# Step counts for the interleaved convolution taps, and an earlier schedule for the FFN weight |w| sums on ACT and SP

A Trainium2 kernel in raw Bass, reviewed for correctness before it was run.

## The reference

~~~python
import numpy as np
import jax
import jax.numpy as jnp
def _softmax(x, axis=-1):
    return jax.nn.softmax(x, axis=axis)
def _gelu(x):
    return jax.nn.gelu(x, approximate=True)
def _silu(x):
    return jax.nn.silu(x)
def _sigmoid(x):
    return jax.nn.sigmoid(x)
def _layernorm(x, axis=-1, eps=1e-05):
    m = jnp.mean(x, axis=axis, keepdims=True)
    v = jnp.var(x, axis=axis, keepdims=True)
    return (x - m) / jnp.sqrt(v + eps)
def _scatter_add(tgt, idx, src, axis=0):
    return tgt.at[idx].add(src)
def _segment_sum(src, seg, n):
    return jax.ops.segment_sum(src, seg, n)
kernel_name = 'mk_seq_postln_d1_jaxref_r4_87d275'
def setup_inputs(seed: int=0):
    np.random.seed(seed)
    _w = jnp.asarray
    def _L0_attn_setup():
        import jax, jax.numpy as jnp
        import numpy as np
        D_MODEL = 512
        D_STATE = 64
        D_CONV = 4
        EXPAND = 2
        D_HEAD = 128
        NGROUPS = 1
        CHUNK = 64
        D_INNER = EXPAND * D_MODEL
        NHEADS = D_INNER // D_HEAD
        CONV_DIM = D_INNER + 2 * NGROUPS * D_STATE
        D_IN_PROJ = 2 * D_INNER + 2 * NGROUPS * D_STATE + NHEADS
        BATCH, SEQLEN = (2, 1024)
        EPS = 1e-05
        def _segsum_exp(dA):
            L = dA.shape[-1]
            cum = jnp.cumsum(dA, axis=-1)
            seg = cum[..., :, None] - cum[..., None, :]
            mask = jnp.tril(jnp.ones((L, L), bool))
            return jnp.where(mask, jnp.exp(jnp.where(mask, seg, 0.0)), 0.0)
        def _ssd(x, dt, A, Bm, Cm, D):
            b, l, h, p = x.shape
            g, n = (Bm.shape[2], Bm.shape[3])
            nc = l // CHUNK
            hpg = h // g
            xr = x.reshape(b, nc, CHUNK, h, p)
            dtr = dt.reshape(b, nc, CHUNK, h)
            Bh = jnp.repeat(Bm.reshape(b, nc, CHUNK, g, n), hpg, axis=3)
            Ch = jnp.repeat(Cm.reshape(b, nc, CHUNK, g, n), hpg, axis=3)
            dA = jnp.moveaxis(dtr * A, -1, -2)
            xdt = xr * dtr[..., None]
            Lmat = _segsum_exp(dA)
            Y_diag = jnp.einsum('bcshn,bczhn,bchsz,bczhp->bcshp', Ch, Bh, Lmat, xdt)
            cum = jnp.cumsum(dA, axis=-1)
            decay_states = jnp.exp(cum[..., -1:] - cum)
            states = jnp.einsum('bczhn,bchz,bczhp->bchpn', Bh, decay_states, xdt)
            chunk_decay = jnp.exp(cum[..., -1])
            def step(carry, inp):
                s, dec = inp
                return (carry * dec[..., None, None] + s, carry)
            init = jnp.zeros((b, h, p, n), x.dtype)
            _, prev_states = jax.lax.scan(step, init, (jnp.moveaxis(states, 1, 0), jnp.moveaxis(chunk_decay, 1, 0)))
            prev_states = jnp.moveaxis(prev_states, 0, 1)
            Y_off = jnp.einsum('bcshn,bchpn,bchs->bcshp', Ch, prev_states, jnp.exp(cum))
            y = (Y_diag + Y_off).reshape(b, l, h, p)
            return y + x * D[None, None, :, None]
        def _forward(u, W_in, conv_w, conv_b, dt_bias, A_log, D, norm_w, W_out):
            b, l, _ = u.shape
            zxbcdt = jnp.einsum('bld,ed->ble', u, W_in)
            z = zxbcdt[..., :D_INNER]
            xBC = zxbcdt[..., D_INNER:D_INNER + CONV_DIM]
            dt = jax.nn.softplus(zxbcdt[..., -NHEADS:] + dt_bias)
            xp = jnp.pad(xBC, ((0, 0), (D_CONV - 1, 0), (0, 0)))
            xconv = conv_b
            for k in range(D_CONV):
                xconv = xconv + xp[:, k:k + l, :] * conv_w[:, k]
            xBC = jax.nn.silu(xconv)
            x = xBC[..., :D_INNER].reshape(b, l, NHEADS, D_HEAD)
            Bm = xBC[..., D_INNER:D_INNER + NGROUPS * D_STATE].reshape(b, l, NGROUPS, D_STATE)
            Cm = xBC[..., D_INNER + NGROUPS * D_STATE:].reshape(b, l, NGROUPS, D_STATE)
            A = -jnp.exp(A_log)
            y = _ssd(x, dt, A, Bm, Cm, D).reshape(b, l, D_INNER)
            yg = y * jax.nn.silu(z)
            var = jnp.mean(yg * yg, axis=-1, keepdims=True)
            yn = yg * jax.lax.rsqrt(var + EPS) * norm_w
            return jnp.einsum('ble,de->bld', yn, W_out)
        key = jax.random.key(seed)
        ks = jax.random.split(key, 8)
        u = jax.random.normal(ks[0], (BATCH, SEQLEN, D_MODEL), jnp.float32)
        W_in = jax.random.normal(ks[1], (D_IN_PROJ, D_MODEL), jnp.float32) * D_MODEL ** (-0.5)
        conv_w = jax.random.normal(ks[2], (CONV_DIM, D_CONV), jnp.float32) * 0.2
        conv_b = jnp.zeros((CONV_DIM,), jnp.float32)
        dt = jnp.exp(jax.random.uniform(ks[3], (NHEADS,)) * (np.log(0.1) - np.log(0.001)) + np.log(0.001))
        dt_bias = dt + jnp.log(-jnp.expm1(-dt))
        A_log = jnp.log(jax.random.uniform(ks[4], (NHEADS,), minval=1.0, maxval=16.0))
        D = jnp.ones((NHEADS,), jnp.float32)
        norm_w = jnp.ones((D_INNER,), jnp.float32)
        W_out = jax.random.normal(ks[5], (D_MODEL, D_INNER), jnp.float32) * D_INNER ** (-0.5)
        return dict(u=u, W_in=W_in, conv_w=conv_w, conv_b=conv_b, dt_bias=dt_bias, A_log=A_log, D=D, norm_w=norm_w, W_out=W_out)
    _L0_attn_in = _L0_attn_setup()
    def _L0_ffn_setup():
        import jax, jax.numpy as jnp
        import numpy as np
        D_MODEL = 512
        D_EXPERT = 2048
        EPS = 1e-08
        def ternary_quant(w):
            scale = jnp.mean(jnp.abs(w)) + EPS
            q = jnp.clip(jnp.round(w / scale), -1.0, 1.0) * scale
            return w + jax.lax.stop_gradient(q - w)
        key = jax.random.key(seed)
        k_x, k_up, k_gate, k_down = jax.random.split(key, 4)
        std_in = 1.0 / np.sqrt(D_MODEL)
        std_exp = 1.0 / np.sqrt(D_EXPERT)
        return {'x': jax.random.normal(k_x, (4, 512, D_MODEL), dtype=jnp.float32), 'W_up': jax.random.normal(k_up, (D_EXPERT, D_MODEL), dtype=jnp.float32) * std_in, 'W_gate': jax.random.normal(k_gate, (D_EXPERT, D_MODEL), dtype=jnp.float32) * std_in, 'W_down': jax.random.normal(k_down, (D_MODEL, D_EXPERT), dtype=jnp.float32) * std_exp}
    _L0_ffn_in = _L0_ffn_setup()
    _d = {'L0_attn_u': _L0_attn_in['u'], 'L0_attn_W_in': _L0_attn_in['W_in'], 'L0_attn_conv_w': _L0_attn_in['conv_w'], 'L0_attn_conv_b': _L0_attn_in['conv_b'], 'L0_attn_dt_bias': _L0_attn_in['dt_bias'], 'L0_attn_A_log': _L0_attn_in['A_log'], 'L0_attn_D': _L0_attn_in['D'], 'L0_attn_norm_w': _L0_attn_in['norm_w'], 'L0_attn_W_out': _L0_attn_in['W_out'], 'L0_ffn_W_up': _L0_ffn_in['W_up'], 'L0_ffn_W_gate': _L0_ffn_in['W_gate'], 'L0_ffn_W_down': _L0_ffn_in['W_down']}
    _x0 = _d['L0_attn_u']
    _d['L0_attn_u'] = jax.random.normal(jax.random.fold_in(jax.random.key(seed), 1), (2, 2048, 512), dtype=_x0.dtype)
    del _x0
    return _d
def reference(L0_attn_u, L0_attn_W_in, L0_attn_conv_w, L0_attn_conv_b, L0_attn_dt_bias, L0_attn_A_log, L0_attn_D, L0_attn_norm_w, L0_attn_W_out, L0_ffn_W_up, L0_ffn_W_gate, L0_ffn_W_down):
    def _L0_attn_ref(u, W_in, conv_w, conv_b, dt_bias, A_log, D, norm_w, W_out):
        import jax, jax.numpy as jnp
        import numpy as np
        D_MODEL = 512
        D_STATE = 64
        D_CONV = 4
        EXPAND = 2
        D_HEAD = 128
        NGROUPS = 1
        CHUNK = 64
        D_INNER = EXPAND * D_MODEL
        NHEADS = D_INNER // D_HEAD
        CONV_DIM = D_INNER + 2 * NGROUPS * D_STATE
        D_IN_PROJ = 2 * D_INNER + 2 * NGROUPS * D_STATE + NHEADS
        BATCH, SEQLEN = (2, 1024)
        EPS = 1e-05
        def _segsum_exp(dA):
            L = dA.shape[-1]
            cum = jnp.cumsum(dA, axis=-1)
            seg = cum[..., :, None] - cum[..., None, :]
            mask = jnp.tril(jnp.ones((L, L), bool))
            return jnp.where(mask, jnp.exp(jnp.where(mask, seg, 0.0)), 0.0)
        def _ssd(x, dt, A, Bm, Cm, D):
            b, l, h, p = x.shape
            g, n = (Bm.shape[2], Bm.shape[3])
            nc = l // CHUNK
            hpg = h // g
            xr = x.reshape(b, nc, CHUNK, h, p)
            dtr = dt.reshape(b, nc, CHUNK, h)
            Bh = jnp.repeat(Bm.reshape(b, nc, CHUNK, g, n), hpg, axis=3)
            Ch = jnp.repeat(Cm.reshape(b, nc, CHUNK, g, n), hpg, axis=3)
            dA = jnp.moveaxis(dtr * A, -1, -2)
            xdt = xr * dtr[..., None]
            Lmat = _segsum_exp(dA)
            Y_diag = jnp.einsum('bcshn,bczhn,bchsz,bczhp->bcshp', Ch, Bh, Lmat, xdt)
            cum = jnp.cumsum(dA, axis=-1)
            decay_states = jnp.exp(cum[..., -1:] - cum)
            states = jnp.einsum('bczhn,bchz,bczhp->bchpn', Bh, decay_states, xdt)
            chunk_decay = jnp.exp(cum[..., -1])
            def step(carry, inp):
                s, dec = inp
                return (carry * dec[..., None, None] + s, carry)
            init = jnp.zeros((b, h, p, n), x.dtype)
            _, prev_states = jax.lax.scan(step, init, (jnp.moveaxis(states, 1, 0), jnp.moveaxis(chunk_decay, 1, 0)))
            prev_states = jnp.moveaxis(prev_states, 0, 1)
            Y_off = jnp.einsum('bcshn,bchpn,bchs->bcshp', Ch, prev_states, jnp.exp(cum))
            y = (Y_diag + Y_off).reshape(b, l, h, p)
            return y + x * D[None, None, :, None]
        def _forward(u, W_in, conv_w, conv_b, dt_bias, A_log, D, norm_w, W_out):
            b, l, _ = u.shape
            zxbcdt = jnp.einsum('bld,ed->ble', u, W_in)
            z = zxbcdt[..., :D_INNER]
            xBC = zxbcdt[..., D_INNER:D_INNER + CONV_DIM]
            dt = jax.nn.softplus(zxbcdt[..., -NHEADS:] + dt_bias)
            xp = jnp.pad(xBC, ((0, 0), (D_CONV - 1, 0), (0, 0)))
            xconv = conv_b
            for k in range(D_CONV):
                xconv = xconv + xp[:, k:k + l, :] * conv_w[:, k]
            xBC = jax.nn.silu(xconv)
            x = xBC[..., :D_INNER].reshape(b, l, NHEADS, D_HEAD)
            Bm = xBC[..., D_INNER:D_INNER + NGROUPS * D_STATE].reshape(b, l, NGROUPS, D_STATE)
            Cm = xBC[..., D_INNER + NGROUPS * D_STATE:].reshape(b, l, NGROUPS, D_STATE)
            A = -jnp.exp(A_log)
            y = _ssd(x, dt, A, Bm, Cm, D).reshape(b, l, D_INNER)
            yg = y * jax.nn.silu(z)
            var = jnp.mean(yg * yg, axis=-1, keepdims=True)
            yn = yg * jax.lax.rsqrt(var + EPS) * norm_w
            return jnp.einsum('ble,de->bld', yn, W_out)
        return _forward(u, W_in, conv_w, conv_b, dt_bias, A_log, D, norm_w, W_out)
    def _L0_ffn_ref(x, W_up, W_gate, W_down):
        import jax, jax.numpy as jnp
        import numpy as np
        D_MODEL = 512
        D_EXPERT = 2048
        EPS = 1e-08
        def ternary_quant(w):
            scale = jnp.mean(jnp.abs(w)) + EPS
            q = jnp.clip(jnp.round(w / scale), -1.0, 1.0) * scale
            return w + jax.lax.stop_gradient(q - w)
        wu = ternary_quant(W_up)
        wg = ternary_quant(W_gate)
        wd = ternary_quant(W_down)
        up = jnp.einsum('bsd,ed->bse', x, wu)
        gate = jnp.einsum('bsd,ed->bse', x, wg)
        hidden = jax.nn.silu(up) * gate
        return jnp.einsum('bse,de->bsd', hidden, wd)
    x = L0_attn_u
    x = _layernorm(x + _L0_attn_ref(x, L0_attn_W_in, L0_attn_conv_w, L0_attn_conv_b, L0_attn_dt_bias, L0_attn_A_log, L0_attn_D, L0_attn_norm_w, L0_attn_W_out), axis=-1)
    x = _layernorm(x + _L0_ffn_ref(x, L0_ffn_W_up, L0_ffn_W_gate, L0_ffn_W_down), axis=-1)
    return x
_drawn_inputs = setup_inputs
def setup_inputs(seed=0):
    import zlib
    import numpy as np
    out = dict(_drawn_inputs(seed))
    spreads = {'L0_attn_conv_b': (0.0, 0.1), 'L0_attn_D': (1.0, 0.2), 'L0_attn_norm_w': (1.0, 0.2)}
    factors = {}
    for name, (base, spread) in spreads.items():
        noise = np.random.default_rng([zlib.crc32(name.encode()), seed]).standard_normal(out[name].shape)
        drawn = base * np.exp(spread * noise) if base else spread * noise
        out[name] = jnp.asarray(drawn.astype(out[name].dtype))
    for name, factor in factors.items():
        out[name] = (out[name] * factor).astype(out[name].dtype)
    return out
~~~

## The kernel before

This version failed with a data race:

~~~text
RaceCondition: Single-core race (core 0)
READ(s_xact_57) without proper synchronization with prior op WRITE(s_xact_57) which is DVE instruction #46, but this READ is only synchronized with DVE instructions through #45.
Prior Instruction I-12569 : DVE TensorScalarPtr wait:S[tap_step]>=4 out=[dt.float32@s_xact_57_set+256:[[2048, 128], [1, 256]]] in=[dt.float32@s_xpre_62_set+778:[[1295, 128], [1, 256]], dt.float32@s_pm_91_set+389:[[461, 128], [1, 1]], dt.float32@s_xact_57_set+256:[[2048, 128], [1, 256]]] op0=AluOpType.mult reverse0=False op1=AluOpType.add reverse1=False apply_transpose=False is_tensor_scalar_addr=False is_scalar_tensor_tensor=True is_tensor_tensor_scan=False negate_second_output=False  update:S[tap_step]++1
Current Instruction I-12572 : DVE TensorScalarPtr out=[dt.float32@s_xact_57_set+256:[[2048, 128], [1, 256]]] in=[dt.float32@s_xpre_62_set+779:[[1295, 128], [1, 256]], dt.float32@s_pm_91_set+390:[[461, 128], [1, 1]], dt.float32@s_xact_57_set+256:[[2048, 128], [1, 256]]] op0=AluOpType.mult reverse0=False op1=AluOpType.add reverse1=False apply_transpose=False is_tensor_scalar_addr=False is_scalar_tensor_tensor=True is_tensor_tensor_scan=False negate_second_output=False  update:S[taps]++1
~~~

Parts that the change does not touch are left out, as marked.

~~~python
class Waits:
    def __init__(self, eng):
        self.eng, self.had = eng, {}
    def wait_ge(self, sem, v):
        if v > self.had.get(id(sem), 0):
            self.had[id(sem)] = v
            self.eng.wait_ge(sem, v)
def build_program(nc, uT, un, win, wdt_d, wout, wffn, par, out):
    import concourse.mybir as mybir
    from contextlib import ExitStack
    F32, F32R, BF16 = mybir.dt.float32, mybir.dt.float32r, mybir.dt.bfloat16
    ALU, AF, AX = mybir.AluOpType, mybir.ActivationFunctionType, mybir.AxisListType.X
    mult, add, sub = ALU.mult, ALU.add, ALU.subtract
    ctx = ExitStack()
    NG, NCH = 16, 32
    base = 16512
    top = [0]
    def sb(name, shape, dt=F32, offset=None):
        size = 2 if dt == BF16 else 4
        for s in shape[1:]:
            size *= s
        size = (size + 31) // 32 * 32
# ... lines 23 to 26 left out
    NJ = 17
# ... lines 28 to 68 left out
    NP = 384 + 36 + 9 + 8 + 24
# ... lines 70 to 91 left out
    ps = [ctx.enter_context(nc.psum_tensor("ps%d" % i, [128, 512], F32)) for i in range(8)]
    IPB, MISC = ps[0:3], ps[3]
    B0, B2, B3 = ps[4:6], ps[6], ps[7]
    UB, GB, DB = (ps[0], ps[2]), (ps[1], ps[3]), ps[4:8]
    x1d = nc.dram_tensor("x1_scratch", [4096, 512], F32, kind="Internal").ap()
    ctd = nc.dram_tensor("ct_scratch", [16, 16, 128], F32, kind="Internal").ap()
    def sem(name):
        return ctx.enter_context(nc.semaphore(name))
# ... lines 100 to 109 left out
    s_ip, s_ipe, s_halo, s_tap3, s_taps, s_silc = sem("ip"), sem("ipe"), sem("halo"), sem("tapthree"), sem("taps"), sem("silc")
    s_tap = sem("tap_step")
    s_DT, s_dte, s_dtT, s_dtr, s_neg = sem("DT"), sem("dte"), sem("dtT"), sem("dtr"), sem("neg")
    s_spexp, s_sp, s_dA, s_CUM = sem("spexp"), sem("sp_step"), sem("dA"), sem("CUM")
# ... lines 114 to 119 left out
    s_ve, s_rs1, s_x1 = sem("ve"), sem("rs1"), sem("x1")
    s_wabs, s_wtot, s_WT, s_scl, s_thr = sem("wabs"), sem("wtot"), sem("WT"), sem("scl"), sem("thr")
    s_lt, s_tern = sem("lt"), sem("tern")
    s_T1, s_x1h, s_x1l = sem("T1"), sem("x1h"), sem("x1l")
# ... lines 124 to 126 left out
    ORDER = [16] + list(range(8, 16)) + list(range(0, 8))
    DVE_LO = [16, 8, 9, 10, 11]
    WHI_ORDER = [16, 8, 9, 10, 12, 11, 13, 14, 15, 1, 0, 2, 3, 4, 7, 6, 5]
    POOL_LO = [12, 13, 14, 0, 15, 1, 2, 3, 7, 6, 5, 4]
    WOHI_ORDER = [2, 0, 4, 6, 3, 1, 5, 7]
    WOLO_ORDER = [0, 4, 3, 2, 1, 6, 5, 7]
    IP_TILES = [[16], [8, 9], [10, 11], [12, 13], [14, 15], [0, 1], [2, 3], [4, 5], [6, 7]]
# ... lines 134 to 141 left out
    def program_pe(e):
# ... lines 143 to 180 left out
        def CUM(n):
            DA = sc16[:, 7, :]
# ... lines 183 to 284 left out
        def free_bank(g, j, mi):
            E = 16 * g + j
# ... lines 287 to 311 left out
        def down(g, j):
            E = 16 * g + j
# ... lines 314 to 375 left out
    def program_act(e):
# ... lines 377 to 388 left out
        def f_uhi(n):
            w.wait_ge(d_u, 16 * (n + 1))
            w.wait_ge(s_ip, 9 * n)
            e.activation(uhi[:], uraw[:], AF.Copy).then_inc(s_uhi, 1)
        def f_zs(n, q):
            k = 5 + q
            w.wait_ge(s_ip, 9 * n + k + 1)
            w.wait_ge(s_gate[0], 2 * n)
            w.wait_ge(s_gate[1], 2 * n)
            e.activation(zs[:, 2 * q:2 * q + 2, :].rearrange("p a t -> p (a t)"),
                         IPB[(9 * n + k) % 3][:], AF.Silu).then_inc(s_ipe, 1)
        def f_xe(n, k):
            nt = 1 if k == 0 else 2
            s0 = 4 if k == 0 else 2 * (k % 2)
            w.wait_ge(s_ip, 9 * n + k + 1)
            if k == 0:
                w.wait_ge(s_taps, 5 * n - 4)
            elif k >= 3:
                w.wait_ge(s_taps, 5 * n + k - 1)
            else:
                w.wait_ge(s_taps, 5 * n + k - 2)
            e.activation(xpre[:, s0:s0 + nt, 3:259],
                         IPB[(9 * n + k) % 3][:, 0:256 * nt].rearrange("p (a t) -> p a t", a=nt),
                         AF.Copy).then_inc(s_ipe, 1)
        def f_silc(n, k):
            w.wait_ge(s_taps, 5 * n + k + 1)
            if k == 0:
                w.wait_ge(s_G, n)
                e.activation(bt[:, :], bcacc[0:64, :], AF.Silu)
                if n >= 2:
                    w.wait_ge(s_Cexp, n_mixed(2 * n - 3))
                e.activation(cd[0:64, n % 2, :], bcacc[64:128, :], AF.Silu)
                e.activation(cd[64:128, n % 2, :], bcacc[64:128, :], AF.Silu).then_inc(s_silc, 1)
            else:
                f0 = 2 * (k - 1)
                e.activation(xact[:, f0:f0 + 2, :], xact[:, f0:f0 + 2, :], AF.Silu).then_inc(s_silc, 1)
        def f_spexp(n):
            w.wait_ge(s_neg, n + 1)
            e.activation(sc16[:, 2, :], sc16[:, 1, :], AF.Exp).then_inc(s_spexp, 1)
        def f_xTe(c, half):
            w.wait_ge(s_TR[half], c + 1)
            if c >= 3:
                w.wait_ge(s_Y, c - 2)
                w.wait_ge(s_xw, c - 2)
            e.activation(xT[:, c % 3, 4 * half:4 * half + 4, :].rearrange("p h s -> p (h s)"),
                         B0[half][:], AF.Copy).then_inc(s_xTe[half], 1)
        def f_seg(c):
            n, odd, m2 = c // 2, c % 2, c % 2
            w.wait_ge(d_bc[m2], bc_n(c))
            w.wait_ge(s_cum, n + 1)
            if c >= 2:
                w.wait_ge(s_Y, c - 1)
                w.wait_ge(s_sqsum, c - 1)
            for h in range(8):
                o = e.activation(mm[:, m2, h, :], bcx[:, m2, h, :], AF.Relu,
                                 bias=cum[:, n % 2, 8 * odd + h:8 * odd + h + 1], scale=-1.0)
            o.then_inc(s_seg, 1)
        def f_E(c):
            m2 = c % 2
            w.wait_ge(s_seg, c + 1)
            e.activation(mm[:, m2, :, :], mm[:, m2, :, :], AF.Exp, scale=-1.0).then_inc(s_E, 1)
            if not fresh(c):
                if c >= 2:
                    w.wait_ge(s_Y, c - 1)
                for a in range(2):
                    r = slice(64 * a, 64 * a + 64)
                    o = e.activation(cx[r, m2, :, :], bcx[r, m2, 4 * a:4 * a + 4, :], AF.Exp)
                o.then_inc(s_expbc, 1)
        def f_dec(c):
            n, odd, m2 = c // 2, c % 2, c % 2
            g, h16 = n % 2, slice(8 * odd, 8 * odd + 8)
            w.wait_ge(s_dd, c + 1)
            if not fresh(c):
                if c > 4:
                    w.wait_ge(s_Sd, n_mixed(c - 4))
                for a in range(2):
                    r = slice(64 * a, 64 * a + 64)
                    e.activation(dct[r, g, odd, :], bcx[r, m2, 4 * a:4 * a + 4, 127], AF.Exp)
            e.activation(ddt[:, g, h16], ddt[:, g, h16], AF.Exp).then_inc(s_dec, 1)
        def f_ygh(c):
            w.wait_ge(s_gate[0], c + 1)
            w.wait_ge(s_gate[1], c + 1)
            e.activation(ygh[:], ygr[:], AF.Copy).then_inc(s_ygh, 1)
        def f_sq(c):
            w.wait_ge(s_gate[0], c + 1)
            w.wait_ge(s_gate[1], c + 1)
            e.activation(mm[:, c % 2, :, :], ygr[:], AF.Square).then_inc(s_sq, 1)
        def wabs(i):
            if i >= 48:
                return
            w.wait_ge(d_ws, 16 * (i + 1))
            e.activation(wst[:], wst[:], AF.Abs, accum_out=wsum[:, i:i + 1]).then_inc(s_wabs, 1)
        def f_x1h(g, k):
            bank = (UB, GB)[k % 2][k // 2]
            w.wait_ge(s_T1, 4 * g + (k + 1 if g else (2, 1, 3, 4)[k]))
            if g == 0:
                w.wait_ge(s_DT, NG)
                w.wait_ge(s_ip, 9 * NG)
                w.wait_ge(s_taps, 5 * NG)
            elif g == 1:
                w.wait_ge(s_OP, NCH)
                w.wait_ge(s_sqsum, NCH)
                w.wait_ge(s_ST, NCH - 1)
            else:
                w.wait_ge(s_gt, 16 * (g - 1))
            e.activation(x1h[g % 2][:, k, :], bank[:], AF.Copy).then_inc(s_x1h, 1)
        def f_sil(g, j):
            E = 16 * g + j
            w.wait_ge(s_up, E + 1)
            w.wait_ge(s_thr, 1)
            if E >= 2:
                w.wait_ge(s_h, E - 1)
            else:
                w.wait_ge(s_Y, NCH)
            e.activation(sil[:, E % 2, :], UB[parity(j)][:], AF.Silu, scale=wsc[:, 4:5]).then_inc(s_sil, 1)
        def f_hh(g, j):
            E = 16 * g + j
            w.wait_ge(s_h, E + 1)
            if E >= 3:
                g3, j3 = (E - 3) // 16, (E - 3) % 16
                w.wait_ge(s_down, 15 * g3 + min(j3, 14) + 1)
                if j3 == 15:
                    w.wait_ge(s_D, 4 * g3 + 4)
            else:
                w.wait_ge(s_Y, NCH)
            e.activation(hh[:, E % 3, :], hf[:, E % 2, :], AF.Copy).then_inc(s_hh, 1)
        f_uhi(0); split_in(16); split_in(8); expA(); split_in(9); split_in(10); f_xe(0, 0); split_in(12)
        split_in(11); f_spexp(0); split_in(13); split_in(14); f_xe(0, 1); split_in(15); split_in(1); split_in(0)
        f_xe(0, 2); split_in(2); split_in(3); split_in(4); f_silc(0, 0); wabs(0); split_in(7); split_in(6)
        split_out(2); f_silc(0, 1); f_xe(0, 3); f_xe(0, 4); split_out(0); split_in(5); f_zs(0, 0)
        f_seg(0); f_silc(0, 2); f_zs(0, 1); f_silc(0, 3); split_out(4); split_out(6); wabs(1)
        f_zs(0, 2); f_uhi(1); f_silc(0, 4); f_zs(0, 3); f_spexp(1); f_E(0); f_xTe(0, 0); f_xTe(0, 1); f_xe(1, 0)
        split_out(3); f_xe(1, 1); f_dec(0); f_xTe(1, 0); f_dec(1); f_seg(1); f_xe(1, 2)
        split_out(1); split_out(5); f_xTe(1, 1); f_E(1); f_silc(1, 0); f_ygh(0); f_sq(0); wabs(2)
        split_out(7); f_silc(1, 1); f_xe(1, 3); f_silc(1, 2); f_xe(1, 4); f_seg(2); f_silc(1, 3); f_sq(1)
        wabs(3); f_ygh(1); f_zs(1, 0); f_silc(1, 4); f_zs(1, 1); f_zs(1, 2); f_xTe(2, 0); f_xTe(2, 1); f_seg(3)
        for n in range(2, NG):
            c = 2 * n - 2
            f_zs(n - 1, 3); f_xTe(c + 1, 1); f_uhi(n); f_E(c); f_E(c + 1); f_xe(n, 0); f_spexp(n); f_dec(c)
            f_xTe(c + 1, 0); f_dec(c + 1); f_xe(n, 1); wabs(3 * n - 2); f_silc(n, 0); f_xe(n, 2); f_ygh(c)
            f_sq(c); f_xe(n, 3); f_silc(n, 1); wabs(3 * n - 1); f_xe(n, 4); f_silc(n, 2); f_seg(c + 2)
            f_silc(n, 3); f_sq(c + 1); wabs(3 * n); f_ygh(c + 1); f_silc(n, 4); f_zs(n, 0); f_zs(n, 1); f_zs(n, 2)
            if n == NG - 1:
                wabs(46); wabs(47); f_dec(c + 2); f_E(c + 2)
            f_xTe(c + 2, 0); f_xTe(c + 2, 1); f_seg(c + 3)
        c = NCH - 2
        f_zs(NG - 1, 3); f_xTe(c + 1, 1); f_E(c + 1); f_xTe(c + 1, 0); f_sq(c); f_x1h(0, 0); f_ygh(c)
        f_x1h(0, 1); f_x1h(0, 3); f_x1h(0, 2); f_sil(0, 0); f_sq(c + 1); f_sil(0, 1); f_ygh(c + 1)
        f_hh(0, 0); f_hh(0, 1); f_sil(0, 2); f_sil(0, 3); f_hh(0, 2); f_hh(0, 3)
        for g in range(8):
            for j in range(16):
                if g == 0 and j < 4:
                    continue
                f_sil(g, j); f_hh(g, j)
                if g < 7 and j in (9, 11):
                    f_x1h(g + 1, j - 9); f_x1h(g + 1, j - 8)
    def program_dve(e):
        w = Waits(e)
        taps_done = [0]
        sp_done = [0]
        def split_in(j):
            w.wait_ge(s_whi, WHI_ORDER.index(j) + 1)
            e.tensor_tensor(wlo[:, j, :, :], wlr[:, j, :, :], whi[:, j, :, :].bitcast(F32), sub).then_inc(s_wlo, 1)
        def split_out(k):
            w.wait_ge(s_wohi, WOHI_ORDER.index(k) + 1)
            e.scalar_tensor_tensor(wolo[:, k, :], wolr[:, k, :], normw[:, k:k + 1], wohi[:, k, :].bitcast(F32),
                                   mult, sub).then_inc(s_wolo, 1)
        def setup():
            w.wait_ge(s_expA, 1)
            e.tensor_scalar(negA[:], negA[:], -1.0, None, mult)
            e.tensor_copy(dtb[:, 0:8], p24[:, 16:24])
            e.tensor_copy(dtb[:, 8:16], p24[:, 16:24]).then_inc(s_negA, 1)
        def skip_diag():
            w.wait_ge(d_par, 16)
            for h in range(8):
                o = e.tensor_scalar(di[:, h, :], ident, p24[:, 8 + h:9 + h], None, mult)
            o.then_inc(s_di, 1)
        def f_ulo(n):
            w.wait_ge(s_uhi, n + 1)
            e.tensor_tensor(ulo[:], uraw[:], uhi[:].bitcast(F32), sub).then_inc(s_ulo, 1)
        def f_taps(n, k):
            nt = 1 if k == 0 else 2
            s0 = 4 if k == 0 else 2 * (k % 2)
            f0 = 8 if k == 0 else 2 * (k - 1)
            w.wait_ge(s_halo, 5 * n + k + 1)
            w.wait_ge(s_tap3, 5 * n + k + 1)
            for tap in range(3):
                for i in range(nt):
                    f = f0 + i
                    dst = bcacc[:] if k == 0 else xact[:, f, :]
                    if tap:
                        w.wait_ge(s_tap, taps_done[0] - nt + 1)
                    o = e.scalar_tensor_tensor(dst, xpre[:, s0 + i, tap:tap + 256], convw[:, f, tap:tap + 1], dst,
                                               mult, add)
                    if tap < 2:
                        taps_done[0] += 1
                        o.then_inc(s_tap, 1)
            o.then_inc(s_taps, 1)
        def f_dte(n):
            w.wait_ge(s_DT, n + 1)
            w.wait_ge(s_dtT, n)
            w.wait_ge(d_ct, 16 * n)
            e.tensor_copy(dts[:], MISC[:, 0:256]).then_inc(s_dte, 1)
        def sp(o):
            sp_done[0] += 1
            o.then_inc(s_sp, 1)
        def f_dtr(n):
            X, NEG = sc16[:, 0, :], sc16[:, 1, :]
            w.wait_ge(s_dtT, n + 1)
            if n:
                w.wait_ge(s_CUM, n)
            else:
                w.wait_ge(s_negA, 1)
            sp(e.tensor_reduce(X, MISC[:, 0:256].rearrange("p (c k h) -> p c h k", c=2, k=4)[:, :, 0:8, :], AX, add))
            w.wait_ge(s_sp, sp_done[0])
            sp(e.tensor_tensor(X, X, dtb[:], add))
            w.wait_ge(s_sp, sp_done[0])
            sp(e.tensor_scalar(NEG, X, 0.0, None, ALU.min))
            w.wait_ge(s_sp, sp_done[0])
            e.scalar_tensor_tensor(NEG, NEG, 2.0, X, mult, sub).then_inc(s_neg, 1)
        def f_dA(n):
            X, NEG, EE, RC, SS, QQ, PP, DA = (sc16[:, i, :] for i in range(8))
            g = n % 2
            w.wait_ge(s_spexp, n + 1)
            sp(e.tensor_scalar(RC, EE, 2.0, None, add))
            w.wait_ge(s_sp, sp_done[0])
            sp(e.reciprocal(RC, RC))
            w.wait_ge(s_sp, sp_done[0])
            sp(e.tensor_tensor(SS, EE, RC, mult))
            w.wait_ge(s_sp, sp_done[0])
            sp(e.tensor_tensor(QQ, SS, SS, mult))
            w.wait_ge(s_sp, sp_done[0])
            sp(e.tensor_scalar(PP, QQ, 1.0 / 15, None, mult))
            for d in (13, 11, 9, 7, 5, 3):
                w.wait_ge(s_sp, sp_done[0])
                sp(e.scalar_tensor_tensor(PP, PP, 1.0 / d, QQ, add, mult))
            w.wait_ge(s_sp, sp_done[0])
            e.scalar_tensor_tensor(PP, PP, 1.0, SS, add, mult)
            sp(e.tensor_scalar(X, X, 0.0, None, ALU.max))
            if n >= 2:
                w.wait_ge(s_M, 2 * n - 2)
                w.wait_ge(s_wz, 2 * n - 2)
            w.wait_ge(s_sp, sp_done[0])
            sp(e.scalar_tensor_tensor(dtv[:, g, :], PP, 2.0, X, mult, add))
            w.wait_ge(s_sp, sp_done[0])
            e.tensor_tensor(DA, dtv[:, g, :], negA[:], mult).then_inc(s_dA, 1)
        def f_cte(n):
            w.wait_ge(s_CUM, n + 1)
            w.wait_ge(d_ct, 16 * n)
            w.wait_ge(s_dtT, n + 1)
            e.tensor_copy(cts[:], MISC[0:16, 32:160]).then_inc(s_cte, 1)
            if n >= 2:
                w.wait_ge(s_seg, 2 * n - 2)
                w.wait_ge(s_dd, 2 * n - 2)
            e.tensor_copy(cum[:, n % 2, :], MISC[:, 0:16]).then_inc(s_cum, 1)
        def f_GM(n):
            q0 = (2 * n) % 4
            w.wait_ge(s_G, n + 1)
            if n >= 2:
                w.wait_ge(s_M, 2 * n - 2)
                w.wait_ge(s_ST, 2 * n - 2)
            e.tensor_tensor(gm[:, q0:q0 + 2, :], MISC[:, 0:256].rearrange("p (c s) -> p c s", c=2),
                            tri.unsqueeze(1).to_broadcast([128, 2, 128]), mult)
            e.tensor_copy(btr[:, q0:q0 + 2, :],
                          MISC[:, 256:384].rearrange("p (c n) -> p c n", c=2)).then_inc(s_GM, 1)
        def f_M(c):
            n, odd, m2 = c // 2, c % 2, c % 2
            w.wait_ge(s_E, c + 1)
            w.wait_ge(s_GM, n + 1)
            w.wait_ge(s_dA, n + 1)
            w.wait_ge(s_sp, sp_done[0])
            for h in range(8):
                o = e.scalar_tensor_tensor(mm[:, m2, h, :], mm[:, m2, h, :],
                                           dtv[:, n % 2, 8 * odd + h:8 * odd + h + 1], gm[:, c % 4, :], mult, mult)
            o.then_inc(s_M, 1)
        def f_dd(c):
            n, odd, m2 = c // 2, c % 2, c % 2
            h16 = slice(8 * odd, 8 * odd + 8)
            w.wait_ge(d_bc[m2], bc_n(c))
            w.wait_ge(s_cum, n + 1)
            if c >= 4:
                w.wait_ge(s_wz, c - 3)
            e.tensor_tensor(ddt[:, n % 2, h16], bcx[:, m2, :, 127], cum[:, n % 2, h16], sub).then_inc(s_dd, 1)
        def f_wz(c):
            n, odd = c // 2, c % 2
            h16 = slice(8 * odd, 8 * odd + 8)
            w.wait_ge(s_dec, c + 1)
            w.wait_ge(s_dA, n + 1)
            if c >= 4:
                w.wait_ge(s_xw, c - 3)
            e.tensor_tensor(wz[:, n % 2, h16], ddt[:, n % 2, h16], dtv[:, n % 2, h16], mult).then_inc(s_wz, 1)
        def f_gate(c, half):
            n = c // 2
            w.wait_ge(s_Y, c + 1)
            w.wait_ge(s_ipe, 9 * n + 7 + 2 * half)
            w.wait_ge(s_OP, c)
            e.tensor_tensor(ygr[:, 4 * half:4 * half + 4, :], B0[half][:].rearrange("p (h s) -> p h s", h=4),
                            zs[:, 4 * half:4 * half + 4, 128 * (c % 2):128 * (c % 2) + 128],
                            mult).then_inc(s_gate[half], 1)
        def f_S(c):
            sv = st[:].rearrange("p h s -> p (h s)")
            w.wait_ge(s_ST, c + 1)
            w.wait_ge(s_S, c)
            if fresh(c):
                o = e.tensor_copy(sv, B3[:])
            else:
                w.wait_ge(s_Sd, n_mixed(c))
                o = e.tensor_tensor(sv, sv, B3[:], add)
            o.then_inc(s_S, 1)
        def f_sqsum(c):
            w.wait_ge(s_sq, c + 1)
            w.wait_ge(s_SQ, c)
            e.tensor_reduce(sqs[:], mm[:, c % 2, :, :].rearrange("p h t -> p t h"), AX, add).then_inc(s_sqsum, 1)
        def f_ms(c):
            w.wait_ge(s_SQ, c + 1)
            if c >= 2:
                w.wait_ge(s_x1, c - 1)
            sq_ps = B3[:, 0:1] if c == NCH - 1 else MISC[:, 0:1]
            e.tensor_scalar(lnb[:, c % 2, 0:1], sq_ps, 1e-5, None, add).then_inc(s_ms, 1)
        def f_r1(c):
            v, r = lnb[:, c % 2, :], rr[:, c % 3, :]
            w.wait_ge(s_OP, c + 1)
            w.wait_ge(s_rs, c + 1)
            w.wait_ge(d_r[c % 3], 16 * (c // 3 + 1))
            e.scalar_tensor_tensor(r, B2[:], v[:, 1:2], r, mult, add).then_inc(s_r1, 1)
            w.wait_ge(s_r1, c + 1)
            e.bn_stats(v[:, 2:8], r).then_inc(s_ln, 1)
# ... lines 716 to 749 left out
        def f_h(g, j):
            E = 16 * g + j
# ... lines 752 to 758 left out
        def f_hl(g, j):
            E = 16 * g + j
# ... lines 761 to 830 left out
    def program_pool(e):
# ... lines 832 to 835 left out
        def f_halo(n, k):
            nt = 1 if k == 0 else 2
            s0 = 4 if k == 0 else 2 * (k % 2)
            f0 = 8 if k == 0 else 2 * (k - 1)
            w.wait_ge(s_ipe, 9 * n + k + 1)
            w.wait_ge(s_halo, 5 * n + k - 4)
            if n % 8 == 0:
                e.memset(xpre[:, s0:s0 + nt, 0:3], 0.0)
            else:
                e.tensor_copy(xpre[:, s0:s0 + nt, 0:3], hal[:, (n - 1) % 2, f0:f0 + nt, :])
            e.tensor_copy(hal[:, n % 2, f0:f0 + nt, :], xpre[:, s0:s0 + nt, 256:259]).then_inc(s_halo, 1)
        def f_tapa(n, k):
            nt = 1 if k == 0 else 2
            s0 = 4 if k == 0 else 2 * (k % 2)
            f0 = 8 if k == 0 else 2 * (k - 1)
# ... lines 851 to 854 left out
            else:
                w.wait_ge(s_TR[0], 2 * n)
                w.wait_ge(s_TR[1], 2 * n)
            for i in range(nt):
                f = f0 + i
                dst = bcacc[:] if k == 0 else xact[:, f, :]
# ... lines 861 to 871 left out
            w.wait_ge(s_M, c + 1)
            w.wait_ge(s_di, 1)
            e.tensor_tensor(mm[:, c % 2, :, :], mm[:, c % 2, :, :], di[:], add).then_inc(s_DI, 1)
        def f_xw(c):
            n, odd, m2 = c // 2, c % 2, c % 2
            h16 = slice(8 * odd, 8 * odd + 8)
            w.wait_ge(s_wz, c + 1)
            w.wait_ge(s_xTe[0], c + 1)
            w.wait_ge(s_xTe[1], c + 1)
            if c >= 2:
                w.wait_ge(s_ST, c - 1)
            e.tensor_tensor(xw[:, m2, :, :], xT[:, c % 3, :, :],
                            wz[:, n % 2, h16].unsqueeze(2).to_broadcast([128, 8, 128]), mult).then_inc(s_xw, 1)
        def f_Sd(c):
            if fresh(c):
                return
            n, odd = c // 2, c % 2
            w.wait_ge(s_Y, c + 1)
            w.wait_ge(s_S, c)
            w.wait_ge(s_dec, c + 1)
            e.tensor_tensor(st[:], st[:], dct[:, n % 2, odd, :].unsqueeze(2).to_broadcast([128, 4, 128]),
                            mult).then_inc(s_Sd, 1)
        def f_ygl(c):
            w.wait_ge(s_ygh, c + 1)
            w.wait_ge(s_sq, c + 1)
            e.tensor_tensor(ygl[:], ygr[:], ygh[:].bitcast(F32), sub).then_inc(s_ygl, 1)
        def f_rs(c):
            w.wait_ge(s_ms, c + 1)
            e.tensor_tensor(lnb[:, c % 2, 1:2], lnb[:, c % 2, 0:1], cst[:, 0:1], ALU.pow).then_inc(s_rs, 1)
        def f_rs1(c):
            w.wait_ge(s_ve, c + 1)
            e.tensor_tensor(lnb[:, c % 2, 11:12], lnb[:, c % 2, 10:11], cst[:, 0:1], ALU.pow).then_inc(s_rs1, 1)
        def f_rs2(g, c):
            w.wait_ge(s_ve2, 4 * g + c + 1)
            e.tensor_tensor(lnb[:, c % 2, 11:12], lnb[:, c % 2, 10:11], cst[:, 0:1], ALU.pow).then_inc(s_rs2, 1)
        e.memset(xT[:, 0, 0, :], 0.0).then_inc(s_zeros, 1)
        e.memset(cst[:, 0:1], -0.5)
        e.memset(cst[:, 1:2], 1.0 / 1024.0).then_inc(s_cst, 1)
        w.wait_ge(s_cst, 1)
        f_tapa(0, 0); f_halo(0, 0); split_in(12); split_in(13); split_in(14); f_tapa(0, 1); split_in(0)
        f_halo(0, 1); split_in(15); f_tapa(0, 2); split_in(1); f_halo(0, 2); split_in(2); split_in(3)
        split_in(7); f_tapa(0, 3); split_in(6); f_halo(0, 3); split_in(5); split_in(4); f_tapa(0, 4); f_halo(0, 4)
        f_Cexp(0); f_tapa(1, 0); f_halo(1, 0); f_xw(0); f_tapa(1, 1); f_halo(1, 1); f_DI(0); f_Cexp(1)
        f_tapa(1, 2); f_halo(1, 2); f_DI(1); f_ygl(0); f_xw(1); f_tapa(1, 3); f_halo(1, 3); f_tapa(1, 4)
        f_halo(1, 4); f_rs(0); f_ygl(1); f_Sd(1); f_rs1(0)
        for n in range(2, NG):
            c = 2 * n - 2
            f_Cexp(c); f_DI(c); f_tapa(n, 0); f_rs(c - 1); f_halo(n, 0); f_tapa(n, 1); f_Sd(c); f_halo(n, 1)
            f_xw(c); f_tapa(n, 2); f_halo(n, 2); f_ygl(c); f_xw(c + 1); f_rs1(c - 1); f_DI(c + 1); f_Cexp(c + 1)
            f_tapa(n, 3); f_halo(n, 3); f_tapa(n, 4); f_halo(n, 4); f_rs(c)
            if n == NG - 1:
                f_Cexp(c + 2)
            f_Sd(c + 1); f_ygl(c + 1); f_rs1(c)
            if n == NG - 1:
                f_xw(c + 2)
        c = NCH - 2
        f_DI(c); f_Cexp(c + 1); f_rs(c - 1); f_DI(c + 1); f_Sd(c); f_ygl(c); f_rs1(c - 1); f_rs(c)
        f_ygl(c + 1); f_rs1(c); f_rs(c + 1); f_rs1(c + 1)
        for g in range(8):
            for c in range(4):
                f_rs2(g, c)
    def program_sp(e):
        w = Waits(e)
        def load_u(n):
            if n:
                w.wait_ge(s_ulo, n)
                w.wait_ge(s_DT, n)
            e.dma_start(uraw[:], uT[n]).then_inc(d_u, 16)
        def store_ct(n):
            w.wait_ge(s_cte, n + 1)
            e.dma_start(ctd[n], cts[:]).then_inc(d_ct, 16)
        def load_bc(c):
            n, odd, m2 = c // 2, c % 2, c % 2
            w.wait_ge(d_ct, 16 * (n + 1))
            if c >= 2:
                if fresh(c - 2):
                    w.wait_ge(s_E, c - 1)
                else:
                    w.wait_ge(s_expbc, n_mixed(c - 2))
                w.wait_ge(s_dec, c - 1)
            e.dma_start(bcx[:, m2, :, :].rearrange("p h s -> p (h s)"),
                        ctd[n, 8 * odd:8 * odd + 8, :].rearrange("h s -> (h s)").partition_broadcast(128)
                        ).then_inc(d_bc[m2], 16)
        def load_wst(i):
            if i >= 48:
                return
            w.wait_ge(s_wabs, i)
            e.dma_start(wst[:], wffn[i % 16, :, i // 16, :]).then_inc(d_ws, 16)
        def load_r0(c):
            if c >= 3:
                w.wait_ge(d_x1[c % 3], 16 * (c // 3))
            e.dma_start(rr[:, c % 3, :], un[128 * c:128 * c + 128, :]).then_inc(d_r[c % 3], 16)
        def store_x1(c):
            w.wait_ge(s_x1, c + 1)
            e.dma_start(x1d[128 * c:128 * c + 128, :], rr[:, c % 3, :]).then_inc(d_x1[c % 3], 16)
        def load_tern(j):
            w.wait_ge(s_ip, 9 * NG)
            if j >= 11:
                w.wait_ge(s_OP, NCH)
            e.dma_start(wraw[:, j, :], wffn[j].rearrange("p m c -> p (m c)")).then_inc(d_w[j], 16)
        def load_x1(g):
            for c in range(4 * g, 4 * g + 4):
                w.wait_ge(d_x1[c % 3], 16 * (c // 3 + 1))
            if g == 0:
                w.wait_ge(s_TR[0], NCH)
                w.wait_ge(s_TR[1], NCH)
            elif g == 1:
                w.wait_ge(s_OP, NCH)
            else:
                for c in range(4):
                    w.wait_ge(d_o[g % 2][c], 16 * (g // 2))
            e.dma_start(x1n[g % 2][:],
                        x1d[512 * g:512 * g + 512, :].rearrange("(c p) d -> p c d", p=128)).then_inc(d_xn[g % 2], 16)
        def store_out(g, c):
            w.wait_ge(s_ln2, 4 * g + c + 1)
            e.dma_start(out[512 * g + 128 * c:512 * g + 128 * c + 128, :],
                        x1n[g % 2][:, c, :]).then_inc(d_o[g % 2][c], 16)
        load_u(0)
        for i, j in enumerate(ORDER):
            e.dma_start(wlr[:, j, :, :], win[j]).then_inc(d_w[j], 16)
            if i == 0:
                e.dma_start(wdr[:], wdt_d).then_inc(d_wdt, 16)
            if i == 2:
                e.dma_start(pm[:], par).then_inc(d_par, 16)
        load_wst(0)
        for k in range(3):
            e.dma_start(wolr[:, k, :], wout[:, k, :]).then_inc(d_wo[k], 16)
        store_ct(0)
        e.dma_start(wolr[:, 3, :], wout[:, 3, :]).then_inc(d_wo[3], 16)
        load_u(1); load_bc(0); load_bc(1)
        e.dma_start(wolr[:, 4, :], wout[:, 4, :]).then_inc(d_wo[4], 16)
        load_wst(1)
        for k in range(5, 8):
            e.dma_start(wolr[:, k, :], wout[:, k, :]).then_inc(d_wo[k], 16)
        load_wst(2); store_ct(1)
        load_bc(2); load_u(2); load_bc(3); load_wst(3); load_r0(0); load_r0(1); load_wst(4); store_ct(2); store_x1(0)
        for n in range(2, NG):
            c = 2 * n - 2
            load_bc(c + 2)
            if n < NG - 1:
                load_u(n + 1)
            load_wst(3 * n - 1); load_bc(c + 3); load_wst(3 * n); load_r0(c); load_r0(c + 1); load_wst(3 * n + 1)
            store_x1(c - 1)
            if n < NG - 1:
                store_ct(n + 1)
            store_x1(c)
        c = NCH - 2
        load_wst(47); load_r0(c); load_x1(0)
        for j in range(11):
            load_tern(j)
        load_r0(c + 1)
        for j in range(11, 16):
            load_tern(j)
        store_x1(c - 1); store_x1(c); load_x1(1); store_x1(c + 1)
        for g in range(8):
            if g >= 1 and g < 7:
                load_x1(g + 1)
            for c in range(4):
                store_out(g, c)
        for i in range(3):
            w.wait_ge(d_x1[i], 16 * ((NCH - 1 - i) // 3 + 1))
        w.wait_ge(d_ct, 16 * NG)
        for i in range(2):
            for c in range(4):
                w.wait_ge(d_o[i][c], 64)
    with ctx, nc.Block() as block:
        @block.sync
        def _(e):
            program_sp(e)
        @block.tensor
        def _(e):
            program_pe(e)
        @block.scalar
        def _(e):
            program_act(e)
        @block.vector
        def _(e):
            program_dve(e)
        @block.gpsimd
        def _(e):
            program_pool(e)
def kernel(L0_attn_u, L0_attn_W_in, L0_attn_conv_w, L0_attn_conv_b, L0_attn_dt_bias, L0_attn_A_log, L0_attn_D,
           L0_attn_norm_w, L0_attn_W_out, L0_ffn_W_up, L0_ffn_W_gate, L0_ffn_W_down):
    import numpy as np
    import concourse.bacc as bacc
    from concourse import mybir
    from concourse.bass_utils import run_bass_kernel_spmd
    f = np.ascontiguousarray
    un = f(np.asarray(L0_attn_u).reshape(4096, 512))
    w = np.asarray(L0_attn_W_in)
    par = np.zeros((128, 461), np.float32)
    par[:, 0:128] = np.eye(128)
    par[:, 128:256] = np.triu(np.ones((128, 128)))
    par[:, 256:384] = 1.0
    cw, cb = np.asarray(L0_attn_conv_w), np.asarray(L0_attn_conv_b)
    par[:, 384:420] = cw.reshape(9, 128, 4).transpose(1, 0, 2).reshape(128, 36)
    par[:, 420:429] = cb.reshape(9, 128).T
    par[:, 429:437] = np.asarray(L0_attn_norm_w).reshape(8, 128).T
    par[:, 437:445] = np.asarray(L0_attn_A_log)[None, :]
    par[:, 445:453] = np.asarray(L0_attn_D)[None, :]
    par[:, 453:461] = np.asarray(L0_attn_dt_bias)[None, :]
    wdt = np.zeros((128, 4, 32), np.float32)
    wdt[:, :, 0:8] = w[2176:].reshape(8, 4, 128).transpose(2, 1, 0)
    wu, wg = (np.asarray(a).reshape(16, 128, 4, 128).transpose(0, 3, 2, 1).reshape(16, 128, 512)
              for a in (L0_ffn_W_up, L0_ffn_W_gate))
    wd = np.asarray(L0_ffn_W_down).T.reshape(16, 128, 512)
    arrays = dict(
        uT=f(un.reshape(16, 256, 4, 128).transpose(0, 3, 2, 1)),
        un=un,
        win=f(w[:2176].reshape(17, 128, 4, 128).transpose(0, 3, 2, 1)),
        wdt=wdt,
        wout=f(np.asarray(L0_attn_W_out).reshape(512, 8, 128).transpose(2, 1, 0)),
        wffn=f(np.stack([wu, wg, wd], axis=2)),
        par=par,
    )
    nc = bacc.Bacc("TRN2", target_bir_lowering=False, num_devices=1)
    ins, feed = [], {}
    for name, a in arrays.items():
        feed["in_" + name] = a
        ins.append(nc.dram_tensor("in_" + name, a.shape, mybir.dt.from_np(a.dtype), kind="ExternalInput").ap())
    out = nc.dram_tensor("out_0_dram", (2, 2048, 512), mybir.dt.float32, kind="ExternalOutput").ap()
    build_program(nc, *ins, out.rearrange("b l d -> (b l) d"))
    r = run_bass_kernel_spmd(nc, [feed], core_ids=[0])
    return r.results[0]["out_0_dram"]
~~~

## The change

The causal convolution runs its first three taps on the Vector engine, with nt = 2 alternating between two channel blocks so that each dependent step has another step in between. Each step now waits for the exact increment of `s_tap` that its own block's previous tap produced, counted from `first`. Of the 48 FFN weight slices that feed the ternary scale, those from slice 5 on move two places earlier: on ACT two extra slices are summed at n = 2 and each later trip sums slices 3n to 3n+2, and on SP the two extra loads stand before the loop. This empties the tail of the last Mamba trip, where two sums and a load used to sit.

~~~diff
--- before.py
+++ after.py
@@ -524,13 +524,16 @@
         wabs(3); f_ygh(1); f_zs(1, 0); f_silc(1, 4); f_zs(1, 1); f_zs(1, 2); f_xTe(2, 0); f_xTe(2, 1); f_seg(3)
         for n in range(2, NG):
             c = 2 * n - 2
             f_zs(n - 1, 3); f_xTe(c + 1, 1); f_uhi(n); f_E(c); f_E(c + 1); f_xe(n, 0); f_spexp(n); f_dec(c)
-            f_xTe(c + 1, 0); f_dec(c + 1); f_xe(n, 1); wabs(3 * n - 2); f_silc(n, 0); f_xe(n, 2); f_ygh(c)
-            f_sq(c); f_xe(n, 3); f_silc(n, 1); wabs(3 * n - 1); f_xe(n, 4); f_silc(n, 2); f_seg(c + 2)
-            f_silc(n, 3); f_sq(c + 1); wabs(3 * n); f_ygh(c + 1); f_silc(n, 4); f_zs(n, 0); f_zs(n, 1); f_zs(n, 2)
+            f_xTe(c + 1, 0); f_dec(c + 1); f_xe(n, 1)
+            if n == 2:
+                wabs(4); wabs(5)
+            wabs(3 * n); f_silc(n, 0); f_xe(n, 2); f_ygh(c)
+            f_sq(c); f_xe(n, 3); f_silc(n, 1); wabs(3 * n + 1); f_xe(n, 4); f_silc(n, 2); f_seg(c + 2)
+            f_silc(n, 3); f_sq(c + 1); wabs(3 * n + 2); f_ygh(c + 1); f_silc(n, 4); f_zs(n, 0); f_zs(n, 1); f_zs(n, 2)
             if n == NG - 1:
-                wabs(46); wabs(47); f_dec(c + 2); f_E(c + 2)
+                f_dec(c + 2); f_E(c + 2)
             f_xTe(c + 2, 0); f_xTe(c + 2, 1); f_seg(c + 3)
         c = NCH - 2
         f_zs(NG - 1, 3); f_xTe(c + 1, 1); f_E(c + 1); f_xTe(c + 1, 0); f_sq(c); f_x1h(0, 0); f_ygh(c)
         f_x1h(0, 1); f_x1h(0, 3); f_x1h(0, 2); f_sil(0, 0); f_sq(c + 1); f_sil(0, 1); f_ygh(c + 1)
@@ -571,14 +574,15 @@
             s0 = 4 if k == 0 else 2 * (k % 2)
             f0 = 8 if k == 0 else 2 * (k - 1)
             w.wait_ge(s_halo, 5 * n + k + 1)
             w.wait_ge(s_tap3, 5 * n + k + 1)
+            first = taps_done[0]
             for tap in range(3):
                 for i in range(nt):
                     f = f0 + i
                     dst = bcacc[:] if k == 0 else xact[:, f, :]
                     if tap:
-                        w.wait_ge(s_tap, taps_done[0] - nt + 1)
+                        w.wait_ge(s_tap, first + (tap - 1) * nt + i + 1)
                     o = e.scalar_tensor_tensor(dst, xpre[:, s0 + i, tap:tap + 256], convw[:, f, tap:tap + 1], dst,
                                                mult, add)
                     if tap < 2:
                         taps_done[0] += 1
@@ -1003,21 +1007,22 @@
         load_wst(1)
         for k in range(5, 8):
             e.dma_start(wolr[:, k, :], wout[:, k, :]).then_inc(d_wo[k], 16)
         load_wst(2); store_ct(1)
-        load_bc(2); load_u(2); load_bc(3); load_wst(3); load_r0(0); load_r0(1); load_wst(4); store_ct(2); store_x1(0)
+        load_bc(2); load_u(2); load_bc(3); load_wst(3); load_r0(0); load_r0(1)
+        load_wst(4); load_wst(5); load_wst(6); store_ct(2); store_x1(0)
         for n in range(2, NG):
             c = 2 * n - 2
             load_bc(c + 2)
             if n < NG - 1:
                 load_u(n + 1)
-            load_wst(3 * n - 1); load_bc(c + 3); load_wst(3 * n); load_r0(c); load_r0(c + 1); load_wst(3 * n + 1)
+            load_wst(3 * n + 1); load_bc(c + 3); load_wst(3 * n + 2); load_r0(c); load_r0(c + 1); load_wst(3 * n + 3)
             store_x1(c - 1)
             if n < NG - 1:
                 store_ct(n + 1)
             store_x1(c)
         c = NCH - 2
-        load_wst(47); load_r0(c); load_x1(0)
+        load_r0(c); load_x1(0)
         for j in range(11):
             load_tern(j)
         load_r0(c + 1)
         for j in range(11, 16):
~~~

## The check

The check is the build for the chip, then a run in the instruction-level simulator with its race detector on. The run must end, and the outputs must be finite and agree with the reference within bounds. The ways it can end:

A. it passes
B. a data race: two accesses to the same memory (SBUF, PSUM or DRAM) that nothing orders, a PSUM bank conflict among them
C. a semaphore race: a wait that different increments can meet, or an increment or clear that is not ordered with a wait and can change what the wait sees
D. deadlock or hang: instructions wait on each other for ever, whether the build finds the cycle, the simulator stops, or the run times out
E. NaN or inf turns up in an output or on the way
F. wrong values: finite, but they differ from the reference by more than the check allows
G. a read of memory that was never written or still holds another tile's data, or an access out of bounds
H. the build refuses the kernel: no space, an operand or instruction that the hardware rules do not allow, or a check of the builder such as low-precision accumulation
I. the chip stops the program with an error

## The review, before the run

**Taps, the place of the reported race.** `w.wait_ge(s_tap, first + (tap - 1) * nt + i + 1)` must name the increment made by tap-1 of the same block.
- With nt = 2, tap 0 raises `s_tap` to first+1 and first+2, and tap 1 raises it to first+3 and first+4. Tap 1 waits for first+1 and first+2; tap 2 waits for first+3 and first+4.
- In the failing case k = 1, `first` is 2 because k = 0 added two. The read at convw column 390 (f = 1, tap 2) now waits for 6. Its producer at column 389 is the sixth increment. The old formula gave 5, which `Waits` had already met.
- With nt = 1 the waits are first+1 and first+2, as before.
- No wait exceeds what has been issued, and values rise monotonically, so `Waits` drops none that is needed.
- Tap 2 of i = 0 carries no increment. The last tap's `s_taps` covers it by Vector program order, as in `f_M`.

**xpre and xact reuse.** For k = 3, `f_xe` waits for `s_taps` 5n+2, so taps(n,1) has left slot 2. For k = 1 it waits for 5n-1, which is taps(n-1,3). Halo writes follow `s_ipe`, hence those same waits. Pool's next write to xact waits for `s_TR`. Safe.

**wst counts.** SP issues 0 to 6 before the loop, then 3n+1, 3n+2 and 3n+3: 7, 8, 9 up to 46, 47, and 48, which returns. ACT runs 0 to 3, then 4 and 5 at n = 2, then 3n to 3n+2, ending at 47. Both lists are complete and in order. `load_wst(i)` waits for `s_wabs` ≥ i and `wabs(i)` waits for 16(i+1). One transfer is in flight, so sharing `d_ws` is unambiguous. Each wsum column is written once and the total stays 48.

**Deadlock, the least trusted place.** `load_wst(5); load_wst(6)` now hold SP until ACT passes `f_xe(2, 1)`, with `store_ct(2)`, `load_bc(4)` and `load_u(3)` queued behind.
- `store_ct(2)` needs cte(2), CUM(2), dA(2) and `f_spexp(2)`. Nothing up to `f_spexp(2)` could have relied on it before either.
- That leaves `f_dec(2)`, `f_xTe(3,0)`, `f_dec(3)` and `f_xe(2,1)`. They need bc(2), bc(3), u(2), dd(2), dd(3), TR(3), ip(2,1) and taps(1,3).
- The loads among these precede `load_wst(4)`, as do r0(0) and r0(1), which r1 uses to free B2.
- `f_dte(2)` and `f_cte(2)` want `d_ct` ≥ 32, which is `store_ct(1)`, also earlier.
- A cycle could come from the unshown PE or DVE order, if it put DT(3) or dte(3) before this work. DT(3) belongs to the next trip and shares MISC with n = 2 work, so this is unlikely.
- For later trips, load 3n+1 takes the slot of old 3n-1, and wabs 3n+1 takes the slot of old wabs 3n-1. The loop's dependence shape is unchanged.

**Ordering lost at the tail.** SP's last `s_wabs` wait is still 47, but wabs(46) now sits earlier in ACT. The following DMAs have their own guards: `load_r0(30)` waits for `d_x1[0]` ≥ 160, `load_x1(0)` for `s_TR` ≥ 32, and `load_tern` for `s_ip` ≥ 144 and, from j = 11, `s_OP` ≥ 32. None needs the s_wabs chain. ACT's first x1h writes wait for `s_DT`, `s_ip` and `s_taps`.

**Other Vector chains.** The dtr/dA steps wait on `s_sp`; PP's unsignalled last update is covered by the following signalled step. bn_stats waits on `s_r1`. No gap found.

**Numerics, shapes and space.** The tap products, the |w| sums and all allocations are unchanged.

The remaining doubt is code past the earlier stop, partly unshown.

A 0.79, B 0.08, C 0.01, D 0.06, E 0.01, F 0.03, G 0.01, H 0.01, I 0.00

Forecast: A

## The result

The version passed the check. It also gave the right result on a Trainium2 chip.

## Why

**The tap chain.** The earlier run decides this place. Its detector stopped at a read of `s_xact_57` that was synchronised only through DVE instruction #45, when the write it needed was #46.

The operands identify the pair. The columns of `s_pm_91` are 384 + 4f + tap, so 389 is f = 1, tap 1, and 390 is f = 1, tap 2. Both belong to k = 1, i = 1, with nt = 2. The wait of 4 printed on the first fits `first` = 2.

The old wait was `taps_done[0] - nt + 1`. During taps 0 and 1 the counter grows with every issue, so the formula slides along with it. In tap 2 the counter stops, because only `if tap < 2:` raises it.

Both blocks of tap 2 therefore asked for 6 - 2 + 1 = 5. The second block needed the sixth increment. `Waits` had already met 5, so it emitted nothing, and the failing instruction is indeed printed without a wait.

The new line is `w.wait_ge(s_tap, first + (tap - 1) * nt + i + 1)`. For tap 2 it gives first + 3 and first + 4, that is 5 and 6. These are exactly the increments of tap 1 for i = 0 and i = 1. With nt = 1 it gives first + 1 and first + 2, as before.

A small slip would be to read `taps_done[0]` in place of the saved `first`. With nt = 2 the tap-1, i = 0 wait would then already be first + 3, when only two increments of that group had been issued. The Vector engine would wait for increments that stand behind it in its own order (not run).

**The single `wst` buffer.** `load_wst(i)` waits for `s_wabs` ≥ i, and `wabs(i)` waits for `d_ws` ≥ 16(i + 1). The buffer thus passes strictly back and forth.
- SP issues 0 to 6 before its loop and 3n + 1 to 3n + 3 inside it. It ends at 47, and 48 returns at once.
- ACT issues 0 to 3, then 4 and 5 at n = 2, then 3n to 3n + 2. It also ends at 47.

Every index appears once on each side, and both sides moved by two. Had the old `load_wst(47)` stayed after the loop, its wait for 47 would already have been met. A second transfer could then overwrite `wst` beside the first transfer or beside `wabs(47)` (not run).

**The early loads and deadlock.** On SP, `load_wst(5); load_wst(6)` stand after `load_bc(2); load_u(2); load_bc(3)` and before `store_ct(2)`. On ACT, `wabs(4); wabs(5)` stand after `f_seg(3)` and after `f_uhi(2)` to `f_xe(2, 1)`. SP therefore waits for ACT to get through those steps, and the loads they use were issued earlier on SP.

If the two loads had been placed before `load_u(2)`, SP would wait for `wabs(4)` while `f_uhi(2)`, earlier in ACT's own order, needed that load. That is a cycle (not run).

From n = 3 on, `load_u(n + 1)` still precedes the trip's first `load_wst`. The first load of a trip still waits for the first `wabs` of the same ACT trip, as before. The entry to the loop got a new shape, and the last two sums and the last load left its tail.

**What the evidence does not settle.** The earlier run stopped early, so it says nothing about the old schedule beyond that point. No run separates the tap fix from the schedule change. The PE order, the DVE order and `bc_n` are in lines left out, so the absence of a cycle at n = 2 rests on the passing run as well as on the printed code.

## On a chip

The VectorE page of the Trainium skill reports that on trn2 one Vector instruction can read stale data from the one before it when no semaphore stands between them, so the tap waits can matter on silicon and not only to the race detector, most plainly with nt = 1, where dependent steps follow each other directly. The page also says that one intervening Vector instruction removed the stale read, so it does not show that the missing wait with nt = 2 would have given wrong values. This version did give the right result on a chip; that a single correct run covers every DMA and engine timing is shown by nothing here.

## The review in hindsight

The review was right. The step that decided it was the count for nt = 2, "tap 2 waits for first+3 and first+4", tied to the failing pair by "The old formula gave 5, which `Waits` had already met". This explains both the message and the missing wait on the printed instruction.

Listing both sides of `wst` to 47, including the 48 that returns, closed the second risk by count.

One step was softer than it needed to be. On deadlock it said that DT(3) "shares MISC with n = 2 work, so this is unlikely". The printed code narrows this further. In the old order `load_u(3)` stood after `load_bc(4)`, which already waited for `f_dec(2)` through `s_dec`. So the only ACT steps that can be newly placed ahead of `load_u(3)` are `f_xTe(3, 0)`, `f_dec(3)` and `f_xe(2, 1)`, followed by the two `wabs`. That would have left three steps to check against the PE and DVE order, although that order is in lines left out.

## What to carry to other kernels

When steps of several independent chains are interleaved on one engine, compute each wait from the increment that its own producer makes, counted from a saved start. A formula on a running counter can go wrong in the last round if that round does not raise the counter. When producer and consumer of a single buffer move to other places in two engines' programs, list the indices on both sides from first to last, then check that every load needed before the consumer's new place is issued before the producer's new wait.
